# Token transformer: softmax attention, random-feature attention, gated eight-expert feed-forward

A Trainium2 kernel in raw Bass, and a series of changes to it. Each change is traced through the code, then its result is given.

The kernel gathers 2048 embedded tokens, runs two attention layers with batch norm, a random-feature attention stage, a further softmax attention and a gated mixture of eight experts. Each engine has its own program: Pool does the opening memsets, the gather and staging copies, the tensor engine multiplies and transposes into the eight banks of `PS`, the scalar engine applies activations and evacuates, and the vector engine reduces, normalises and adds. Attention runs in 24 steps, one for each batch and head group, with `QT`, `KT`, `P` and `OS` used in two slots by `c % 2`. Named semaphores with rising counts order the engines across loops, some of them preset so that the first turn passes. Inside the vector engine, `Chain` counts instructions on `dve_step` and waits for the running total.

## The inputs

The reference program's inputs, by name, type and shape:

~~~text
x: int32 [8, 256]
L0_tok_emb: float32 [8000, 192]
L0_tok_Wq: float32 [64, 192]
L0_tok_bq: float32 [192]
L0_tok_Wk: float32 [64, 192]
L0_tok_bk: float32 [192]
L0_tok_Wv: float32 [64, 192]
L0_tok_bv: float32 [192]
L0_tok_Wf: float32 [192, 192]
L0_tok_bf: float32 [192]
L0_tok_g1: float32 [192]
L0_tok_b1: float32 [192]
L0_tok_g2: float32 [192]
L0_tok_b2: float32 [192]
L0_attn_Wq: float32 [192, 192]
L0_attn_Wk: float32 [192, 192]
L0_attn_Wv: float32 [192, 192]
L0_attn_Wo: float32 [192, 192]
L0_attn_proj: float32 [64, 16]
L0_ffn_ln1_g: float32 [192]
L0_ffn_ln1_b: float32 [192]
L0_ffn_qkv_w: float32 [192, 576]
L0_ffn_qkv_b: float32 [576]
L0_ffn_proj_w: float32 [192, 192]
L0_ffn_proj_b: float32 [192]
L0_ffn_ln2_g: float32 [192]
L0_ffn_ln2_b: float32 [192]
L0_ffn_gate_w: float32 [192, 8]
L0_ffn_w1: float32 [8, 192, 768]
L0_ffn_b1: float32 [8, 768]
L0_ffn_w2: float32 [8, 768, 192]
L0_ffn_b2: float32 [8, 192]
~~~

## The kernel

This version passes the check below. Parts that the changes do not touch are left out, as marked.

~~~python
from contextlib import ExitStack
import numpy as np
import concourse.bass as bass
from concourse import mybir
F32 = mybir.dt.float32
BF16 = mybir.dt.bfloat16
I32 = mybir.dt.int32
ALU = mybir.AluOpType
ACT = mybir.ActivationFunctionType
AX = mybir.AxisListType.X
B, S, D, V = 8, 256, 192, 8000
T = B * S
H, HD = 12, 16
G, J = 3, 4
DC = D // 3
C1 = D - 128
M = 64
E, HID = 8, 768
HT = HID // 128
NT = T // 128
QT_ = S // 128
CH = 512
NCH = T // CH
LAYERS = 2
LAYER_LINKS = 84
STEPS = B * G
BN_EPS, LN_EPS, RF_EPS = 1e-5, 1e-5, 1e-4
class Chain:
    def __init__(self, eng, sem):
        self.eng, self.sem, self.base, self.k = eng, sem, 0, 0
    def put(self, ins):
        ins.then_inc(self.sem, 1)
        self.k += 1
    def wait(self):
        self.eng.wait_ge(self.sem, self.base + self.k)
    def link(self, ins):
        self.put(ins)
        self.wait()
    def enter(self, i, per):
        saved = self.base, self.k
        self.base, self.k = i * per + self.base + self.k, 0
        return saved, per
    def leave(self, mark, turns):
        (base, k), per = mark
        assert self.k == per, (self.k, per)
        self.base, self.k = base, k + turns * per
def build(nc, a, out):
    with ExitStack() as ctx:
        def sb(name, shape, dt=F32):
            return ctx.enter_context(nc.sbuf_tensor(name, shape, dt))
        def sem(name):
            return ctx.enter_context(nc.semaphore(name))
        PS = ctx.enter_context(nc.psum_tensor("PS", [128, 8, CH], F32))
# ... lines 54 to 113 left out
        def carve(n, dt=F32):
            flat = w2_s[:].rearrange("p e t d -> p (e t d)")[:, carved[0]:carved[0] + n]
            carved[0] += n
            assert carved[0] <= E * HT * D
            return flat if dt == F32 else flat.bitcast(dt)
        QT = carve(2 * S).rearrange("p (k q) -> p k q", k=2)
        KT = carve(2 * S).rearrange("p (k q) -> p k q", k=2)
        QTb = carve(S, BF16).rearrange("p (k q) -> p k q", k=2)
        KTb = carve(S, BF16).rearrange("p (k q) -> p k q", k=2)
        VA = carve(G * QT_ * J * 32).rearrange("p (g t j d) -> p g t j d", g=G, t=QT_, j=J)
        rmax = carve(QT_ * J * 32).rearrange("p (t j d) -> p t j d", t=QT_, j=J)
        FW = QT_ * H * M
        early = w1_1_all[:].rearrange("p e n -> p (e n)")
        P = early[:, 0:8 * QT_ * S].rearrange("p (n j t q) -> p n j t q", n=4, j=2, t=QT_)
        KP, QP = (early[:, n * FW:(n + 1) * FW].rearrange("p (t h m) -> p t h m", t=QT_, h=H) for n in range(2))
        QPT = early[:, 2 * FW:3 * FW].rearrange("p (t q n) -> p t q n", t=QT_, n=128)
        QK = early[:, 3 * FW:4 * FW].rearrange("p (g k q) -> p g k q", g=G, k=2)
        OS = carve(2 * S).rearrange("p (k q) -> p k q", k=2)
        rsum = carve(S)
        on = carve(S)
        stats = sb("stats", [128, 2, NCH, 6])
        mv = sb("mv", [128, 2, 2])
        eps_t = sb("eps_t", [128, 1])
        bn_s = sb("bn_s", [128, 3, 2])
        HB = sb("HB", [128, 2, HT, CH])
        sq = HB[:, 1, 0:4].rearrange("p (k c) q -> p k c q", k=2)
        rstd = HB[:, 1, 4:6]
        SQ = carve(G * 2 * S).rearrange("p (g k q) -> p g k q", g=G, k=2)
        VB = carve(QT_ * H * (HD + 1)).rearrange("p (t h d) -> p t h d", t=QT_, h=H)
        fmax = sb("fmax", [128, 2, QT_, H])
        fsub = sb("fsub", [128, 2, QT_, H])
        stab = sb("stab", [H, 1])
        stab_d = sb("stab_d", [H, H])
        CTX = carve(H * (HD + 1)).rearrange("p (q h d) -> p q h d", q=H // 2, h=2)
        oinv = sb("oinv", [128, QT_, H])
        ob = carve(QT_ * D).rearrange("p (t d) -> p t d", t=QT_)
        obT0 = carve(S)
        obT1 = carve(S)[0:C1]
        lgT, gatesT = (HB[0:E, 0].rearrange("p m q -> p (m q)")[:, 0:T], HB[0:E, 1].rearrange("p m q -> p (m q)")[:, 0:T])
        lg = sb("lg", [128, NT, E])
        gt = sb("gt", [128, 6, NT, E])
        gs = sb("gs", [128, 6, NT])
        gT_b = sb("gT_b", [E, S])
        names = """const_in weights_in moe_in pad_done out_done
            idx_ready pool_set dve_step emb_sum emb_ps emb_ev h_ready
            in_ready proj_ps qkv_ev cast_done smax_ps smax_red mT_ps aug_done st_ps p_ready av_ps os_ev dn_ps o_done
            bn_var bn_root bn1_done ffn_ps lnm_ps ln_cent ln_sq lnv_ps ln_root ln_norm ln_aff
            rf_v rf_vev rf_qk rf_qkev rf_diag rf_diagev rf_dd rf_fmax rf_stT rf_std rf_stb rf_sub rf_exp rf_eps rf_ctx rf_ctxev
            rf_qpT rf_qpTev rf_out rf_o rf_oT rf_oTev rf_y rf_done
            xp_ps x2_done res_done lg_ps lg_ev lgT_ps gate_arg gate_exp gates_done gT_ps gT_ev
            fin_in fin_ps fin_cp fin_ev up_ps hid_ready down_ps y_done""".split()
        s = {n: sem(n) for n in names}
        rows_in = [sem(f"rows_in{b}") for b in range(B)]
        ctx.enter_context(nc.allow_non_contiguous_dma(reason="small vectors laid onto partitions once"))
        block = ctx.enter_context(nc.Block())
        consts = [(ident, a["c_ident"]), (perm_o, a["c_perm_o"]), (perm_s, a["c_perm_s"]), (head_ones, a["c_head_ones"]),
                  (pos, a["c_pos"].rearrange("(t p) d -> p t d", p=128)), (expert_no, a["c_expert_no"]),
                  (tok_idx, a["x"].rearrange("b (t p) -> p (b t)", p=128))]
        pads = []
        def by_head(w):
            return w.rearrange("c (g j d) -> c g j d", g=G, j=J)
        heads = []
        for w, src, lo, n, r0 in ((tok_wq, a["L0_tok_Wq"], 0, DC, 0), (tok_wk, a["L0_tok_Wk"], 0, DC, DC),
                                  (rf_wq0, a["L0_attn_Wq"], 0, 128, 0), (rf_wq1, a["L0_attn_Wq"], 128, C1, 0),
                                  (rf_wk0, a["L0_attn_Wk"], 0, 128, 0), (rf_wk1, a["L0_attn_Wk"], 128, C1, 0)):
            for g in range(G):
                heads.append((w[r0:r0 + n, g, :, 0:HD], by_head(src)[lo:lo + n, g]))
        qkv_w = a["L0_ffn_qkv_w"]
        for w, part, lo, n in ((ff_wq0, 0, 0, 128), (ff_wq1, 0, 128, C1), (ff_wk0, 1, 0, 128), (ff_wk1, 1, 128, C1)):
            for g in range(G):
                heads.append((w[0:n, g, :, 0:HD], by_head(qkv_w[:, part * D:(part + 1) * D])[lo:lo + n, g]))
        def bias_cols(t, v):
            return [(t[32 * j:32 * j + HD, :], v.rearrange("(g j d) -> j d g", g=G, j=J)[j]) for j in range(J)]
        qkv_b = a["L0_ffn_qkv_b"]
        heads += bias_cols(tok_qb, a["L0_tok_bq"]) + bias_cols(tok_kb, a["L0_tok_bk"])
        heads += bias_cols(ff_qb, qkv_b[0:D]) + bias_cols(ff_kb, qkv_b[D:2 * D])
        heads += [(rf_proj[32 * j:32 * j + HD, j, :], a["c_projT"]) for j in range(J)]
        def row(v):
            return v.rearrange("(a d) -> a d", a=1)
        def cols(t, k, v):
            return [(t[:, k, 0:1], v[0:128].rearrange("(p a) -> p a", a=1)),
                    (t[0:C1, k, 1:2], v[128:D].rearrange("(p a) -> p a", a=1))]
        plain = [(tok_wv[0:C1, :], a["L0_tok_Wv"]), (tok_wv[C1:, :], row(a["L0_tok_bv"])),
                 (tok_wf0[:], a["L0_tok_Wf"][0:128, :]), (tok_wf1[0:C1, :], a["L0_tok_Wf"][128:D, :]),
                 (tok_wf1[C1:, :], row(a["L0_tok_bf"])),
                 (rf_wv0[:], a["L0_attn_Wv"][0:128, :]), (rf_wv1[:], a["L0_attn_Wv"][128:D, :]),
                 (rf_wo0[:], a["L0_attn_Wo"][0:128, :]), (rf_wo1[:], a["L0_attn_Wo"][128:D, :]),
# ... lines 201 to 213 left out
        late += [(w2_s[:, e], a["L0_ffn_w2"][e].rearrange("(t p) d -> p t d", p=128)) for e in range(E)]
        zeroed = [tok_wq, tok_wk, rf_wq0, rf_wq1, rf_wk0, rf_wk1, ff_wq0, ff_wq1, ff_wk0, ff_wk1, rf_proj, tok_qb, ff_qb]
        MEMSETS = len(zeroed) + 11
        WEIGHTS_IN = 16 * (len(plain) + len(heads))
        @block.sync
        def _(sp):
            for dst, src in consts:
                sp.dma_start(dst[:], src).then_inc(s["const_in"], 16)
            sp.dma_start(tok_kb[:], a["c_kones"]).then_inc(s["pad_done"], 16)
            sp.dma_start(ff_kb[:], a["c_kones"]).then_inc(s["pad_done"], 16)
            for dst, src in plain:
                sp.dma_start(dst, src).then_inc(s["weights_in"], 16)
            sp.wait_ge(s["pad_done"], 32)
            sp.wait_ge(s["pool_set"], MEMSETS)
            for dst, src in heads:
                sp.dma_start(dst, src).then_inc(s["weights_in"], 16)
            for dst, src in moe:
                sp.dma_start(dst, src).then_inc(s["moe_in"], 16)
            sp.wait_ge(s["o_done"], (LAYERS + 1) * STEPS)
            for dst, src in late:
                sp.dma_start(dst, src).then_inc(s["moe_in"], 16)
            sp.wait_ge(s["y_done"], 4 + NCH * 4 * E)
            sp.dma_start(out.rearrange("b (t p) d -> p (b t) d", p=128), rows[:]).then_inc(s["out_done"], 16)
            sp.wait_ge(s["out_done"], 16)
        @block.gpsimd
        def _(pool):
            k = 0
            for t in zeroed:
                nc.gpsimd.memset(t[:], 0.0).then_inc(s["pool_set"], 1)
                k += 1
            for t, v in ((mean_w[:], 1.0 / D), (ones12[:], 1.0), (eps_t[:], BN_EPS), (VA, 1.0), (VB, 1.0), (rmax, 0.0),
                         (hT1[C1:, :], 1.0), (nT1[C1:, :], 1.0), (CTX, 0.0),
                         (bn_g[64:, :, 1:2], 0.0), (bn_b[64:, :, 1:2], 0.0)):
                pool.wait_ge(s["pool_set"], k)
                nc.gpsimd.memset(t, v).then_inc(s["pool_set"], 1)
                k += 1
            assert k == MEMSETS
            pool.wait_ge(s["idx_ready"], 1)
            for t in range(NT):
                pool.indirect_dma_start(rows[:, t, :], None, a["L0_tok_emb"],
                                        bass.IndirectOffsetOnAxis(ap=idx_a[:, t:t + 1], axis=0)).then_inc(rows_in[t // QT_], 16)
            def then(value, name):
                pool.wait_ge(s["pool_set"], MEMSETS)
                pool.wait_ge(s[name], value)
            def copy_in(src0, src1, b, slot):
                cols = bass.ds(b * S, S)
                nc.gpsimd.tensor_copy(in0[:, slot, :], src0[:, cols]).then_inc(s["in_ready"], 1)
                nc.gpsimd.tensor_copy(in1[:, slot, :], src1[:, cols]).then_inc(s["in_ready"], 1)
            def attention(src0, src1, s0):
                def turn(c, i):
                    then(3 * s0 + 18 * i + (3 * c + 2), "qkv_ev")
                    nc.gpsimd.tensor_copy(QTb[:, c % 2, :], QT[:, c % 2, :]).then_inc(s["cast_done"], 1)
                    nc.gpsimd.tensor_copy(KTb[:, c % 2, :], KT[:, c % 2, :]).then_inc(s["cast_done"], 1)
                    if c % G == 0 and c // G + 1 < B:
                        copy_in(src0, src1, 2 * i + c // G + 1, (c // G + 1) % 2)
                copy_in(src0, src1, 0, 0)
                for c in range(3):
                    turn(c, 0)
                with pool.Fori(0, 3) as i:
                    for c in range(3, 9):
                        turn(c, i)
                for c in range(21, STEPS):
                    turn(c, 0)
            with pool.Fori(0, LAYERS) as l:
                then(l + 1, "h_ready")
                attention(hT0, hT1, l * STEPS)
            pool.wait_ge(s["ln_norm"], 2 * NCH)
            with pool.Fori(0, B) as b:
                then(b * 2 + 1, "rf_done")
                copy_in(nT0, nT1, b, 0)
            pool.wait_ge(s["ln_aff"], 2 * NCH)
            attention(nT0, nT1, LAYERS * STEPS)
            pool.wait_ge(s["res_done"], 2)
            pool.wait_ge(s["gT_ev"], 1)
            with pool.Fori(0, B) as b:
                then(b + 1, "fin_ps")
                cols = bass.ds(b * S, S)
                nc.gpsimd.tensor_copy(in0[:, 0, :], hT0[:, cols]).then_inc(s["fin_in"], 1)
                nc.gpsimd.tensor_copy(in1[0:C1, 0, :], hT1[0:C1, cols]).then_inc(s["fin_in"], 1)
                nc.gpsimd.tensor_copy(gT_b[:], gatesT[:, cols]).then_inc(s["fin_in"], 1)
        @block.tensor
        def _(pe):
            pe.sem_inc(s["fin_ps"], 1)
            pe.sem_inc(s["down_ps"], 8)
            pe.wait_ge(s["const_in"], 16 * len(consts))
            for b in range(B):
                pe.wait_ge(s["emb_sum"], b + 1)
                if b >= 4:
                    pe.wait_ge(s["emb_ev"], 2 * (b - 3))
                for t in range(QT_):
                    pe.transpose(PS[:, 2 * (b % 4), 128 * t:128 * t + 128], rows[:, QT_ * b + t, 0:128], ident[:])
                    last = pe.transpose(PS[0:C1, 2 * (b % 4) + 1, 128 * t:128 * t + 128], rows[:, QT_ * b + t, 128:D],
                                        ident[:])
                last.then_inc(s["emb_ps"], 1)
            def proj(c, step, wq, wk, wv, batch2):
                g, pb = c % G, (c // G) % 2
# ... lines 310 to 341 left out
            def turn_max(c, step):
                pe.wait_ge(s["smax_red"], 4 * (step + 1))
                for t in range(QT_):
                    last = pe.transpose(PS[:, 4, 128 * t:128 * t + 128], rmax[:, t].rearrange("p j d -> p (j d)"),
                                        ident[:])
                last.then_inc(s["mT_ps"], 1)
            def scores(c, step):
                p = c % 2
                pe.wait_ge(s["aug_done"], step + 1)
                for h in range(2):
                    if c > 0:
                        pe.wait_ge(s["p_ready"], 2 * step + h - 1)
                    for t in range(QT_):
                        for j in (2 * h, 2 * h + 1):
                            last = pe.matmul(PS[:, j, S * t:S * t + S],
                                             KT[32 * j:32 * j + 32, p, 128 * t:128 * t + 128],
                                             QT[32 * j:32 * j + 32, p, :], start=True, stop=True)
                    last.then_inc(s["st_ps"], 1)
            def weigh(c, step):
                if c > 0:
                    pe.wait_ge(s["os_ev"], step)
                pe.wait_ge(s["p_ready"], 2 * (step + 1))
                pe.wait_ge(s["qkv_ev"], 3 * step + 3 * (min(c + 2, STEPS - 1) - c + 1))
                for j in range(J):
                    for t in range(QT_):
                        last = pe.matmul(PS[32 * j:32 * j + 32, 7, 0:S], VA[:, c % G, t, j, :],
                                         P[:, 2 * (c % 2) + j // 2, j % 2, t, :], start=t == 0, stop=t == QT_ - 1,
                                         skip_group_check=True)
                last.then_inc(s["av_ps"], 1)
            def dense(c, step):
                lo = 64 * (c % G % 2)
                pe.wait_ge(s["os_ev"], step + 1)
                if c == STEPS - 1:
                    pe.wait_ge(s["o_done"], step)
                pe.matmul(PS[lo:lo + 64, 5, 0:S], perm_o[:], OS[:, c % 2, :], start=True, stop=True)
                pe.matmul(PS[lo:lo + 64, 5, S:2 * S], perm_s[:], OS[:, c % 2, :], start=True, stop=True)\
                  .then_inc(s["dn_ps"], 1)
            def attention(s0, b0, wq, wk, wv):
                def pj(c, i):
                    proj(c, s0 + 6 * i + c, wq, wk, wv, 2 * (b0 + 2 * i + c // G + 1))
# ... lines 382 to 407 left out
            def linear(w0, w1, x0, x1, done):
                for c in range(NCH):
                    cs = slice(CH * c, CH * c + CH)
                    for k, (lo, n) in enumerate(((0, 128), (128, C1))):
                        pe.matmul(PS[0:n, 2 * c + k, :], w0[:, lo:lo + n], x0[:, cs], start=True, stop=False)
                        pe.matmul(PS[0:n, 2 * c + k, :], w1[:, lo:lo + n], x1[:, cs], start=False, stop=True)\
                          .then_inc(s[done], 1)
            def layer_norm(x0, x1, y0, y1, n, src_ready=None):
                if src_ready:
                    pe.wait_ge(s[src_ready[0]], src_ready[1])
                for c in range(NCH):
                    cs = slice(CH * c, CH * c + CH)
                    pe.matmul(PS[:, c, :], mean_w[:], x0[:, cs], start=True, stop=False)
                    pe.matmul(PS[:, c, :], mean_w[0:C1, :], x1[0:C1, cs], start=False, stop=True).then_inc(s["lnm_ps"], 1)
                for c in range(NCH):
                    pe.wait_ge(s["ln_sq"], 2 * (n * NCH + c + 1))
                    pe.matmul(PS[:, 4 + c, :], mean_w[:], sq[:, c % 2, 0, :], start=True, stop=False)
                    pe.matmul(PS[:, 4 + c, :], mean_w[0:C1, :], sq[0:C1, c % 2, 1, :], start=False, stop=True)\
                      .then_inc(s["lnv_ps"], 1)
            pe.wait_ge(s["weights_in"], WEIGHTS_IN)
            pe.wait_ge(s["pool_set"], MEMSETS)
            with pe.Fori(0, LAYERS) as l:
                attention(l * STEPS, l * B, [(tok_wq, 0)], [(tok_wk, 0)], [(tok_wv, 1)])
                pe.wait_ge(s["bn1_done"], l + 1)
                linear(tok_wf0, tok_wf1, hT0, hT1, "ffn_ps")
            layer_norm(hT0, hT1, nT0, nT1, 0, ("h_ready", LAYERS + 1))
            IN0 = 2 * B * LAYERS
            with pe.Fori(0, B) as b:
# ... lines 436 to 512 left out
            linear(ff_wp0, ff_wp1, oT0, oT1, "xp_ps")
            pe.wait_ge(s["x2_done"], 2 * NCH)
            layer_norm(xT0, xT1, nT0, nT1, 3)
            pe.wait_ge(s["moe_in"], 16 * (len(moe) + len(late)))
            pe.wait_ge(s["ln_aff"], 4 * NCH)
            for c in range(NCH):
                cs = slice(CH * c, CH * c + CH)
                pe.matmul(PS[0:E, c, :], gate0[:], nT0[:, cs], start=True, stop=False)
                pe.matmul(PS[0:E, c, :], gate1[:], nT1[0:C1, cs], start=False, stop=True).then_inc(s["lg_ps"], 1)
            pe.wait_ge(s["lg_ev"], NCH)
            for t in range(NT):
                last = pe.transpose(PS[:, 4, E * t:E * t + E], lgT[:, 128 * t:128 * t + 128], ident[0:E, 0:E])
            last.then_inc(s["lgT_ps"], 1)
            pe.wait_ge(s["gates_done"], 1)
            for t in range(NT):
                last = pe.transpose(PS[0:E, t // 4, 128 * (t % 4):128 * (t % 4) + 128], gt[:, 5, t, :], ident[:])
            last.then_inc(s["gT_ps"], 1)
            pe.wait_ge(s["gT_ev"], 1)
            with pe.Fori(0, B) as b:
                pe.wait_ge(s["fin_in"], b * 3 + 3)
                pe.wait_ge(s["fin_ev"], b + 1)
                for t in range(QT_):
                    ts = slice(128 * t, 128 * t + 128)
                    pe.matmul(PS[:, 5 + t, 0:D], gT_b[:, ts], b2_s[:], start=True, stop=True)
                    pe.transpose(PS[:, 5 + t, D:D + 128], in0[:, 0, ts], ident[:])
                    last = pe.transpose(PS[:, 5 + t, D + 128:2 * D], in1[0:C1, 0, ts], ident[0:C1, 0:C1])
                last.then_inc(s["fin_ps"], 1)
            def up(c, cs, e):
                for m in range(HT):
                    k = HT * e + m
                    pe.wait_ge(s["hid_ready"], c * (E * HT) + (k + 1))
                    pe.matmul(PS[:, k % 4, :], w1_0[:, e, 128 * m:128 * m + 128], nT0[:, cs], start=True, stop=False)
                    pe.matmul(PS[:, k % 4, :], w1_1[:, e, 128 * m:128 * m + 128], nT1[0:C1, cs], start=False, stop=True)\
                      .then_inc(s["up_ps"], 1)
            def down(c, e):
                pe.wait_ge(s["hid_ready"], c * (E * HT) + (HT * (e + 1) + 4))
                for q in range(4):
                    pe.wait_ge(s["y_done"], c * (4 * E) + (4 * e + q + 1))
                    for m in range(HT):
                        last = pe.matmul(PS[:, 4 + q, 0:D], HB[:, e % 2, m, 128 * q:128 * q + 128], w2_s[:, e, m, :],
                                         start=m == 0, stop=m == HT - 1)
                    last.then_inc(s["down_ps"], 1)
            pe.wait_ge(s["fin_ev"], B + 1)
            with pe.Fori(0, NCH) as c:
                cs = bass.ds(c * CH, CH)
                up(c, cs, 0)
                for e in range(E):
                    if e + 1 < E:
                        up(c, cs, e + 1)
                    down(c, e)
        @block.scalar
        def _(act):
            act.sem_inc(s["hid_ready"], 4)
            act.wait_ge(s["pool_set"], MEMSETS)
            for b in range(B):
                act.wait_ge(s["emb_ps"], b + 1)
                nc.scalar.copy(hT0[:, S * b:S * b + S], PS[:, 2 * (b % 4), 0:S]).then_inc(s["emb_ev"], 1)
                nc.scalar.copy(hT1[0:C1, S * b:S * b + S], PS[0:C1, 2 * (b % 4) + 1, 0:S]).then_inc(s["emb_ev"], 1)
            def exps(c, step, scale):
                for h in range(2):
                    act.wait_ge(s["st_ps"], 2 * step + (h + 1))
                    nc.scalar.activation(P[:, 2 * (c % 2) + h].rearrange("p j t q -> p (j t q)"),
                                         PS[:, 2 * h:2 * h + 2, :].rearrange("p b q -> p (b q)"), ACT.Exp,
                                         scale=scale).then_inc(s["p_ready"], 1)
            def read_out(c, step):
                act.wait_ge(s["av_ps"], step + 1)
                nc.scalar.copy(OS[:, c % 2, :], PS[:, 7, 0:S]).then_inc(s["os_ev"], 1)
            def qkv(c, step, func, qb, kb):
                g = c % G
                act.wait_ge(s["proj_ps"], step + 1)
                nc.scalar.activation(QT[:, c % 2, :], PS[:, 6, 0:S], func, bias=qb[:, g:g + 1]).then_inc(s["qkv_ev"], 1)
                nc.scalar.activation(KT[:, c % 2, :], PS[:, 6, S:2 * S], func, bias=kb[:, g:g + 1]).then_inc(s["qkv_ev"], 1)
                nc.scalar.activation(VA[:, g, :, :, 0:HD],
                                     PS[:, 7, S:S + 128].rearrange("p (t j d) -> p t j d", t=QT_, j=J), func)\
                  .then_inc(s["qkv_ev"], 1)
            def attention(s0, func, qb, kb, scale):
                def turn(c, i):
                    step = s0 + 6 * i + c
                    exps(c, step, scale)
                    if c > 0:
                        read_out(c - 1, step - 1)
                    if c + 2 < STEPS:
                        qkv(c + 2, step + 2, func, qb, kb)
                qkv(0, s0, func, qb, kb)
                qkv(1, s0 + 1, func, qb, kb)
# ... lines 598 to 628 left out
            with act.Fori(0, LAYERS) as l:
                attention(l * STEPS, ACT.Relu, tok_qb, tok_kb, float(D) ** -0.5)
                for n in range(2):
                    act.wait_ge(s["bn_var"], l * 4 + 2 * (n + 1))
                    nc.scalar.activation(bn_s[:, 2, :], mv[:, :, 1], ACT.Sqrt, bias=eps_t[:, 0:1])\
                      .then_inc(s["bn_root"], 1)
            layer_norm(nT0, nT1, 0)
# ... lines 636 to 675 left out
            with act.Fori(0, NCH) as c:
                for e in range(E):
                    for m in range(HT):
# ... lines 679 to 682 left out
                        nc.scalar.activation(HB[:, e % 2, m, :], PS[:, k % 4, :], ACT.Gelu, bias=b1_s[:, e, m:m + 1])\
                          .then_inc(s["hid_ready"], 1)
        @block.vector
        def _(dve):
            dve.sem_inc(s["rf_done"], 1)
            dve.sem_inc(s["fin_ev"], 1)
            dve.sem_inc(s["y_done"], 4)
            ch = Chain(dve, s["dve_step"])
            tt, ts_, stt = nc.vector.tensor_tensor, nc.vector.tensor_scalar, nc.vector.scalar_tensor_tensor
            dve.wait_ge(s["const_in"], 16 * len(consts))
            ch.link(ts_(idx_b[:], tok_idx[:], 0, V, ALU.is_lt, ALU.mult))
            ch.link(tt(idx_b[:], idx_b[:], tok_idx[:], ALU.add))
            ts_(idx_a[:], idx_b[:], 0, V - 1, ALU.max, ALU.min).then_inc(s["idx_ready"], 1)
            for b in range(B):
                dve.wait_ge(rows_in[b], 32)
                r = rows[:, QT_ * b:QT_ * b + QT_, :]
                if b > 0:
                    dve.wait_ge(s["emb_sum"], b)
                ch.link(tt(ob[:], r, pos[:], ALU.add))
                tt(r, r, ob[:], ALU.add).then_inc(s["emb_sum"], 1)
            dve.wait_ge(s["emb_ev"], 2 * B)
            dve.sem_inc(s["h_ready"], 1)
            def maxima(c, step):
                for j in range(J):
                    dve.wait_ge(s["smax_ps"], 4 * step + (j + 1))
                    nc.vector.tensor_reduce(rmax[:, :, j, HD], PS[:, 4 + j % 2, :].rearrange("p (t k) -> p t k", t=QT_),
                                            AX, ALU.max).then_inc(s["smax_red"], 1)
                dve.wait_ge(s["mT_ps"], step + 1)
                q = QT[:, c % 2, :]
                tt(q, q, PS[:, 4, 0:S], ALU.subtract).then_inc(s["aug_done"], 1)
            def normalise(c, step, b, add):
                g = c % G
                lo, cols = 64 * (g % 2), bass.ds(b * S, S)
                rs = slice(lo, lo + 64)
                dve.wait_ge(s["dn_ps"], step + 1)
                ch.link(nc.vector.reciprocal(rsum[rs, :], PS[rs, 5, S:2 * S]))
                if add:
                    dst = (hT0, hT1)[g // 2][rs, cols]
                    ch.link(tt(on[rs, :], PS[rs, 5, 0:S], rsum[rs, :], ALU.mult))
                    tt(dst, dst, on[rs, :], ALU.add).then_inc(s["o_done"], 1)
                else:
                    tt((oT0, oT1)[g // 2][rs, cols], PS[rs, 5, 0:S], rsum[rs, :], ALU.mult).then_inc(s["o_done"], 1)
            def attention(s0, add):
                def turn(c, i):
                    step = s0 + 6 * i + c
                    if c + 1 < STEPS:
                        maxima(c + 1, step + 1)
                    if c > 0:
                        normalise(c - 1, step - 1, 2 * i + (c - 1) // G, add)
                maxima(0, s0)
                for c in range(3):
                    turn(c, 0)
                per = 12 if add else 6
                with dve.Fori(0, 3) as i:
                    mark = ch.enter(i, per)
                    for c in range(3, 9):
                        turn(c, i)
                    ch.leave(mark, 3)
                for c in range(21, STEPS):
                    turn(c, 0)
                normalise(STEPS - 1, s0 + STEPS - 1, B - 1, add)
            def batch_norm(n, done, roots):
                for c in range(NCH):
                    cs = slice(CH * c, CH * c + CH)
                    ch.put(nc.vector.bn_stats(stats[:, 0, c, :], hT0[:, cs]))
                    ch.put(nc.vector.bn_stats(stats[0:C1, 1, c, :], hT1[0:C1, cs]))
                ch.wait()
                ch.put(nc.vector.memset(mv[C1:, 1, :], 0.0))
                nc.vector.bn_aggr(mv[:, 0, :], stats[:, 0].rearrange("p c k -> p (c k)")).then_inc(s["bn_var"], 1)
                nc.vector.bn_aggr(mv[0:C1, 1, :], stats[0:C1, 1].rearrange("p c k -> p (c k)")).then_inc(s["bn_var"], 1)
                scale, shift, part = bn_s[:, 0, :], bn_s[:, 1, :], bn_s[:, 2, :]
                dve.wait_ge(s["bn_root"], roots)
                ch.link(nc.vector.reciprocal(part, part))
                ch.link(tt(scale, part, bn_g[:, n, :], ALU.mult))
                ch.link(tt(part, mv[:, :, 0], scale, ALU.mult))
                ch.link(tt(shift, bn_b[:, n, :], part, ALU.subtract))
                ch.link(ts_(hT0[:], hT0[:], bn_s[:, 0, 0:1], bn_s[:, 1, 0:1], ALU.mult, ALU.add))
                ts_(hT1[0:C1, :], hT1[0:C1, :], bn_s[0:C1, 0, 1:2], bn_s[0:C1, 1, 1:2], ALU.mult, ALU.add)\
                    .then_inc(s[done], 1)
            def add_linear(x0, x1, ps, at):
                for c in range(NCH):
                    cs = slice(CH * c, CH * c + CH)
                    dve.wait_ge(s[ps], at + (2 * c + 2))
                    for k, (x, n) in enumerate(((x0, 128), (x1, C1))):
                        yield tt(x[0:n, cs], x[0:n, cs], PS[0:n, 2 * c + k, :], ALU.add)
            def layer_norm(x0, x1, y0, y1, n):
                for c in range(NCH):
                    cs = slice(CH * c, CH * c + CH)
                    dve.wait_ge(s["lnm_ps"], n * NCH + c + 1)
                    tt(y0[:, cs], x0[:, cs], PS[:, c, :], ALU.subtract).then_inc(s["ln_cent"], 1)
                    tt(y1[0:C1, cs], x1[0:C1, cs], PS[0:C1, c, :], ALU.subtract).then_inc(s["ln_cent"], 1)
                for c in range(NCH):
                    cs = slice(CH * c, CH * c + CH)
                    dve.wait_ge(s["ln_root"], n * NCH + c + 1)
                    ch.link(nc.vector.reciprocal(rstd[:, c % 2, :], rstd[:, c % 2, :]))
                    tt(y0[:, cs], y0[:, cs], rstd[:, c % 2, :], ALU.mult).then_inc(s["ln_norm"], 1)
                    tt(y1[0:C1, cs], y1[0:C1, cs], rstd[0:C1, c % 2, :], ALU.mult).then_inc(s["ln_norm"], 1)
            dve.wait_ge(s["weights_in"], WEIGHTS_IN)
            with dve.Fori(0, LAYERS) as l:
                mark = ch.enter(l, LAYER_LINKS)
                attention(l * STEPS, True)
                dve.wait_ge(s["o_done"], l * STEPS + STEPS)
                batch_norm(0, "bn1_done", l * 2 + 1)
                for ins in add_linear(hT0, hT1, "ffn_ps", l * (2 * NCH)):
                    ch.put(ins)
                ch.wait()
                batch_norm(1, "h_ready", l * 2 + 2)
                ch.leave(mark, LAYERS)
            dve.wait_ge(s["h_ready"], LAYERS + 1)
            layer_norm(hT0, hT1, nT0, nT1, 0)
            dd = [PS[:, 3 * (1 - k):3 * (1 - k) + 3, :].rearrange("p b (h m) -> p (b h) m", m=M) for k in range(2)]
            with dve.Fori(0, B) as b:
# ... lines 795 to 797 left out
                def wide(v):
                    return v[:, :, None].broadcast_to([128, QT_ * H, M])
                dve.wait_ge(s["rf_diag"], b + 1)
                nc.vector.tensor_copy(fsub[:].rearrange("p k t h -> p (k t h)"), PS[:, 7, 0:2 * QT_ * H])\
                    .then_inc(s["rf_diagev"], 1)
                dve.wait_ge(s["rf_dd"], b * 2 + 1)
                nc.vector.tensor_reduce(flat[1], dd[1], AX, ALU.max).then_inc(s["rf_fmax"], 1)
                dve.wait_ge(s["rf_stT"], b + 1)
                ch.link(nc.vector.tensor_reduce(stab[:], PS[0:H, 7, 0:S], AX, ALU.max))
                ts_(stab_d[:], ident[0:H, 0:H], stab[:, 0:1], None, ALU.mult).then_inc(s["rf_std"], 1)
                dve.wait_ge(s["rf_dd"], b * 2 + 2)
                ch.link(nc.vector.tensor_reduce(flat[0], dd[0], AX, ALU.max))
                ch.link(tt(sub[0], flat[0], sub[0], ALU.add))
                dve.wait_ge(s["rf_stb"], b + 1)
                ch.link(tt(fsub[:, 1], fsub[:, 1], PS[:, 7, 256:256 + H][:, None, :].broadcast_to([128, QT_, H]), ALU.add))
                for k, X in ((1, KP), (0, QP)):
                    tt(X.rearrange("p t h m -> p (t h) m"), dd[k], wide(sub[k]), ALU.subtract).then_inc(s["rf_sub"], 1)
# ... lines 815 to 820 left out
                oi = oinv[:].rearrange("p t h -> p (t h)")
                ch.link(nc.vector.reciprocal(oi, o[:, :, HD]))
                ch.link(tt(ob[:].rearrange("p t (h d) -> p (t h) d", d=HD), o[:, :, 0:HD],
                           oi[:, :, None].broadcast_to([128, QT_ * H, HD]), ALU.mult))
                dve.sem_inc(s["rf_o"], 1)
                dve.wait_ge(s["rf_y"], b + 1)
                for k, (x, n) in enumerate(((hT0, 128), (hT1, C1))):
# ... lines 828 to 841 left out
            def by_token(v):
                return v[:, :, None].broadcast_to([128, NT, E])
            numbers = expert_no[:, None, :].broadcast_to([128, NT, E])
            dve.wait_ge(s["lgT_ps"], 1)
            ch.link(nc.vector.tensor_copy(lg[:].rearrange("p t e -> p (t e)"), PS[:, 4, 0:NT * E]))
            logits = lg[:]
            for n in range(2):
                top, first, pick = gs[:, n, :], gs[:, 3, :], gt[:, 3 + n]
                ch.link(nc.vector.tensor_reduce(top, logits, AX, ALU.max))
                ch.link(tt(gt[:, 0], logits, by_token(top), ALU.is_equal))
                ch.link(stt(gt[:, 1], gt[:, 0], -float(2 * E), numbers, ALU.mult, ALU.add))
                ch.link(nc.vector.tensor_reduce(first, gt[:, 1], AX, ALU.min))
                ch.link(tt(pick, gt[:, 1], by_token(first), ALU.is_equal))
                if n == 0:
                    ch.link(stt(gt[:, 2], pick, -3e38, lg[:], ALU.mult, ALU.add))
                    logits = gt[:, 2]
            tt(gs[:, 2, :], gs[:, 1, :], gs[:, 0, :], ALU.subtract).then_inc(s["gate_arg"], 1)
            dve.wait_ge(s["gate_exp"], 1)
            ch.link(ts_(gs[:, 4, :], gs[:, 2, :], 1.0, None, ALU.add))
            ch.link(nc.vector.reciprocal(gs[:, 4, :], gs[:, 4, :]))
            ch.link(tt(gs[:, 5, :], gs[:, 2, :], gs[:, 4, :], ALU.mult))
            ch.link(tt(gt[:, 0], gt[:, 3], by_token(gs[:, 4, :]), ALU.mult))
            ch.link(tt(gt[:, 1], gt[:, 4], by_token(gs[:, 5, :]), ALU.mult))
            tt(gt[:, 5], gt[:, 0], gt[:, 1], ALU.add).then_inc(s["gates_done"], 1)
            with dve.Fori(0, B) as b:
                dve.wait_ge(s["fin_cp"], b + 1)
                r = rows[:, bass.ds(b * QT_, QT_), :]
                tt(r, r, PS[:, 5:7, 0:D], ALU.add).then_inc(s["fin_ev"], 1)
            dve.wait_ge(s["fin_ev"], B + 1)
            with dve.Fori(0, NCH) as c:
                for e in range(E):
# ... lines 873 to 877 left out
def constants():
# ... lines 879 to 896 left out
    c["c_expert_no"] = np.tile(np.arange(E, dtype=np.float32), (128, 1))
    return c
def kernel(**inputs):
# ... lines 900 to 906 left out
    for name, v in given.items():
# ... lines 908 to 910 left out
        aps[name] = nc.dram_tensor(f"in_{name}", v.shape, mybir.dt.from_np(v.dtype), kind="ExternalInput").ap()
    out = nc.dram_tensor("out_0", (B, S, D), F32, kind="ExternalOutput").ap()
# ... lines 913 to 916 left out
~~~

## The check

Each version is built for the chip and then run in the instruction-level simulator with its race detector on. The run must end, and the outputs must be finite and agree with the reference within bounds. A version can fail by a data race (a PSUM bank conflict among them), a semaphore race, a deadlock, NaN or inf, wrong values, a read of memory that it has not written, or a refusal by the build. The simulator fills memory that was never written with NaN and refuses most reads of bytes that still belong to an earlier tile.

## Change 1, to the kernel above

~~~diff
--- before.py
+++ after.py
@@ -155,7 +155,7 @@
         gs = sb("gs", [128, 6, NT])
         gT_b = sb("gT_b", [E, S])
         names = """const_in weights_in moe_in pad_done out_done
-            idx_ready pool_set dve_step emb_sum emb_ps emb_ev h_ready
+            idx_ready pool_set pool_turn dve_step emb_sum emb_ps emb_ev h_ready
             in_ready proj_ps qkv_ev cast_done smax_ps smax_red mT_ps aug_done st_ps p_ready av_ps os_ev dn_ps o_done
             bn_var bn_root bn1_done ffn_ps lnm_ps ln_cent ln_sq lnv_ps ln_root ln_norm ln_aff
             rf_v rf_vev rf_qk rf_qkev rf_diag rf_diagev rf_dd rf_fmax rf_stT rf_std rf_stb rf_sub rf_exp rf_eps rf_ctx rf_ctxev
@@ -253,8 +253,8 @@
                 pool.indirect_dma_start(rows[:, t, :], None, a["L0_tok_emb"],
                                         bass.IndirectOffsetOnAxis(ap=idx_a[:, t:t + 1], axis=0)).then_inc(rows_in[t // QT_], 16)
             def then(value, name):
-                pool.wait_ge(s["pool_set"], MEMSETS)
                 pool.wait_ge(s[name], value)
+                pool.sem_inc(s["pool_turn"], 1)
             def copy_in(src0, src1, b, slot):
                 cols = bass.ds(b * S, S)
                 nc.gpsimd.tensor_copy(in0[:, slot, :], src0[:, cols]).then_inc(s["in_ready"], 1)
@@ -747,7 +747,7 @@
                     ch.put(nc.vector.bn_stats(stats[:, 0, c, :], hT0[:, cs]))
                     ch.put(nc.vector.bn_stats(stats[0:C1, 1, c, :], hT1[0:C1, cs]))
                 ch.wait()
-                ch.put(nc.vector.memset(mv[C1:, 1, :], 0.0))
+                ch.link(nc.vector.memset(mv[C1:, 1, :], 0.0))
                 nc.vector.bn_aggr(mv[:, 0, :], stats[:, 0].rearrange("p c k -> p (c k)")).then_inc(s["bn_var"], 1)
                 nc.vector.bn_aggr(mv[0:C1, 1, :], stats[0:C1, 1].rearrange("p c k -> p (c k)")).then_inc(s["bn_var"], 1)
                 scale, shift, part = bn_s[:, 0, :], bn_s[:, 1, :], bn_s[:, 2, :]
~~~

The change has `then` increment a new semaphore `pool_turn` after its wait instead of waiting on `pool_set`, and makes the `mv` memset in `batch_norm` a `ch.link`. Two things are to be checked: whether every Pool copy behind `then` is still ordered after the memsets whose bytes it reads, and whether the `dve_step` counts waited for in `batch_norm` agree with `LAYER_LINKS` on each turn.

Thirteen `zeroed` memsets and eleven listed ones make `MEMSETS` 24, each adding one to `pool_set`. Before each of the eleven, Pool executes `pool.wait_ge(s["pool_set"], k)`, with `k` the number already issued. The copies behind `then` read memset bytes in `hT1[C1:, :]` and `nT1[C1:, :]`, memsets 20 and 21. The waits for 20 and 21 stand on Pool before memsets 21 and 22, and the last is for 23. Only the memset of `bn_b` lies beyond them, and no copy there reads `bn_b`. The vector engine uses it after `weights_in`, whose `heads` transfers the sync engine issues behind `pool_set` 24.

`link` calls `put` and then waits, so both add one to `k`. A layer has 24 `normalise` calls of two links, 48; two `batch_norm` calls of 8 + 1 + 5, 28; and eight additions: 84, which is `LAYER_LINKS`. The new waits are for counts 57 and 79 above a base of `l` times 84 plus 10. Every increment they count belongs to a vector instruction already issued, so they clear.

Verdict: it passes the check.

Result: the version passed the check.

## Change 2, to the kernel above

This one passes the check and is taken as given; a later change starts from it.

~~~diff
--- before.py
+++ after.py
@@ -253,8 +253,8 @@
                 pool.indirect_dma_start(rows[:, t, :], None, a["L0_tok_emb"],
                                         bass.IndirectOffsetOnAxis(ap=idx_a[:, t:t + 1], axis=0)).then_inc(rows_in[t // QT_], 16)
             def then(value, name):
+                pool.wait_ge(s[name], value)
                 pool.wait_ge(s["pool_set"], MEMSETS)
-                pool.wait_ge(s[name], value)
             def copy_in(src0, src1, b, slot):
                 cols = bass.ds(b * S, S)
                 nc.gpsimd.tensor_copy(in0[:, slot, :], src0[:, cols]).then_inc(s["in_ready"], 1)
@@ -747,7 +747,7 @@
                     ch.put(nc.vector.bn_stats(stats[:, 0, c, :], hT0[:, cs]))
                     ch.put(nc.vector.bn_stats(stats[0:C1, 1, c, :], hT1[0:C1, cs]))
                 ch.wait()
-                ch.put(nc.vector.memset(mv[C1:, 1, :], 0.0))
+                ch.link(nc.vector.memset(mv[C1:, 1, :], 0.0))
                 nc.vector.bn_aggr(mv[:, 0, :], stats[:, 0].rearrange("p c k -> p (c k)")).then_inc(s["bn_var"], 1)
                 nc.vector.bn_aggr(mv[0:C1, 1, :], stats[0:C1, 1].rearrange("p c k -> p (c k)")).then_inc(s["bn_var"], 1)
                 scale, shift, part = bn_s[:, 0, :], bn_s[:, 1, :], bn_s[:, 2, :]
~~~

## Change 3, on top of change 2

~~~diff
--- before.py
+++ after.py
@@ -155,7 +155,7 @@
         gs = sb("gs", [128, 6, NT])
         gT_b = sb("gT_b", [E, S])
         names = """const_in weights_in moe_in pad_done out_done
-            idx_ready pool_set dve_step emb_sum emb_ps emb_ev h_ready
+            idx_ready pool_set pool_turn dve_step emb_sum emb_ps emb_ev h_ready
             in_ready proj_ps qkv_ev cast_done smax_ps smax_red mT_ps aug_done st_ps p_ready av_ps os_ev dn_ps o_done
             bn_var bn_root bn1_done ffn_ps lnm_ps ln_cent ln_sq lnv_ps ln_root ln_norm ln_aff
             rf_v rf_vev rf_qk rf_qkev rf_diag rf_diagev rf_dd rf_fmax rf_stT rf_std rf_stb rf_sub rf_exp rf_eps rf_ctx rf_ctxev
@@ -552,7 +552,6 @@
                         last = pe.matmul(PS[:, 4 + q, 0:D], HB[:, e % 2, m, 128 * q:128 * q + 128], w2_s[:, e, m, :],
                                          start=m == 0, stop=m == HT - 1)
                     last.then_inc(s["down_ps"], 1)
-            pe.wait_ge(s["fin_ev"], B + 1)
             with pe.Fori(0, NCH) as c:
                 cs = bass.ds(c * CH, CH)
                 up(c, cs, 0)
~~~

The change removes the tensor engine's wait on `fin_ev` before the expert loop and declares a semaphore `pool_turn` that nothing uses. Two things are to be checked: whether the first matmuls of `up` into `PS` banks 0 to 3 follow the last reads of those banks, and whether the first matmuls of `down` into banks 5 and 6 follow the vector engine's last `rows` addition from them.

The gate transposes fill banks 0 to 3 through `t // 4`, and `pe.wait_ge(s["gT_ev"], 1)` follows them. The loop over `B` then writes banks 5 and 6 only. In `up`, `k` 0 to 3 wait for `hid_ready` 1 to 4, preset by `act.sem_inc(s["hid_ready"], 4)`, and write banks 0 to 3 after that evacuation. This place holds.

The vector engine presets `fin_ev` to 1 and adds one for each `tt(r, r, PS[:, 5:7, 0:D], ALU.add)`, reaching 9. The tensor engine's last wait, at `b` 7, is for 8, which covers seven additions. The eighth waits for `fin_cp` 8 and reads what that same turn wrote. After `up` for experts 0 and 1, whose waits on `hid_ready` go to 12, `down(0, 0)` waits for `hid_ready` 10, that is four preset and six Gelus, and for `y_done` 2 at `q` 1, inside the preset 4. Neither semaphore records the eighth addition.

Its read of bank 5 is therefore unordered against the matmul into `PS[:, 4 + q, 0:D]`. The Trainium skill, "PSUM — Partial Sum Buffer", makes such an overlap in one bank and quadrant a collision.

Verdict: it fails with a data race.

Result: the version failed with a data race.

~~~text
PsumBankConflict: PSUM bank conflict (core 0): PE WRITE(PS) and the earlier DVE READ(PS) both use PSUM bank 5, partitions 0-31, and nothing orders them: the earlier instruction is DVE instruction #892 and engine PE is only synchronized with DVE instructions through #891. Two engines may not access one 2048-byte PSUM bank within the same 32-partition quadrant at the same time, reads included and whether or not their bytes overlap (here partitions 0-127 on DVE and 0-127 on PE): the bank is one single-ported RAM per partition and the hardware does not arbitrate. On trn2 the NEFF runs to completion and NRT reports TRAINIUM_NC_ERROR_TYPE_PSUM_COLLISION (NRT_EXEC_COMPLETED_WITH_ERR, code 1004), a colliding read can return corrupted data and a colliding Activation or DVE write is mostly dropped; measured for every pairing of a PE write, an Activation read or write and a DVE read or write in one block, clean across quadrants and across banks. Order the two with a semaphore wait, or put them on different banks. (neuron-cc's scheduler fences such pairs, in a pass concourse does not run; Tile serializes the accesses to each PSUM bank.)
[cut]
~~~

## Change 4, on top of change 1

~~~diff
--- before.py
+++ after.py
@@ -747,7 +747,7 @@
                     ch.put(nc.vector.bn_stats(stats[:, 0, c, :], hT0[:, cs]))
                     ch.put(nc.vector.bn_stats(stats[0:C1, 1, c, :], hT1[0:C1, cs]))
                 ch.wait()
-                ch.link(nc.vector.memset(mv[C1:, 1, :], 0.0))
+                ch.put(nc.vector.memset(mv[C1:, 1, :], 0.0))
                 nc.vector.bn_aggr(mv[:, 0, :], stats[:, 0].rearrange("p c k -> p (c k)")).then_inc(s["bn_var"], 1)
                 nc.vector.bn_aggr(mv[0:C1, 1, :], stats[0:C1, 1].rearrange("p c k -> p (c k)")).then_inc(s["bn_var"], 1)
                 scale, shift, part = bn_s[:, 0, :], bn_s[:, 1, :], bn_s[:, 2, :]
~~~

The change turns the memset of `mv[C1:, 1, :]` in `batch_norm` from a `ch.link` back into a `ch.put`, so no wait follows it directly. Two things are to be checked: whether the memset has landed before the scalar engine reads `mv[:, :, 1]` behind `bn_var`, and whether the next `ch.link` still waits for a `dve_step` value that counts the memset.

The memset writes `mv[C1:, 1, :]`, partitions 64 to 127, so its output starts in quadrant 2. The next vector instruction, the first `bn_aggr`, writes `mv[:, 0, :]` from partition 0, quadrant 0. The Trainium skill, "VectorE: DVE Perf Modes", models an instruction whose output starts in another quadrant than the last output into that memory as held until every earlier Vector instruction has finished. Both `bn_var` increments of a call sit on the two `bn_aggr`, and the scalar engine waits for `l * 4 + 2 * (n + 1)`, which needs both. The memset has finished before `mv[:, :, 1]` is read.

`put` attaches an increment and adds one to `k`, exactly as `link` does before its wait. In the first `batch_norm` of a layer the memset is count 57 and the reciprocal 58; in the second they are 79 and 80. The wait after the reciprocal is for that full total, so it includes the memset. `tt(part, mv[:, :, 0], scale, ALU.mult)`, which reads the other zeroed column, comes two links later.

Verdict: it passes the check.

Result: the version passed the check.
